# A change to a kernel

A Trainium2 kernel in raw Bass. Each change is traced through the code before it is run; then its result is given, and at the end why.

## The inputs

From the reference program:

~~~python
kernel_name = 'mk_lm_tower_d1_tok_ids1024_r4_ac8eb6'
~~~

The reference program's inputs, by name, type and shape:

~~~text
x: int32 [2, 2048]
L0_tok_emb: float32 [8000, 256]
L0_tok_wq: float32 [256, 256]
L0_tok_bq: float32 [256]
L0_tok_wk: float32 [256, 256]
L0_tok_bk: float32 [256]
L0_tok_wv: float32 [256, 256]
L0_tok_bv: float32 [256]
L0_tok_wo: float32 [256, 256]
L0_tok_bo: float32 [256]
L0_attn_f_in_w: float32 [1024, 256]
L0_attn_f_conv_w: float32 [512, 4]
L0_attn_f_conv_b: float32 [512]
L0_attn_f_xproj_w: float32 [48, 512]
L0_attn_f_dt_w: float32 [512, 16]
L0_attn_f_dt_b: float32 [512]
L0_attn_f_A_log: float32 [512, 16]
L0_attn_f_D: float32 [512]
L0_attn_f_out_w: float32 [256, 512]
L0_attn_b_in_w: float32 [1024, 256]
L0_attn_b_conv_w: float32 [512, 4]
L0_attn_b_conv_b: float32 [512]
L0_attn_b_xproj_w: float32 [48, 512]
L0_attn_b_dt_w: float32 [512, 16]
L0_attn_b_dt_b: float32 [512]
L0_attn_b_A_log: float32 [512, 16]
L0_attn_b_D: float32 [512]
L0_attn_b_out_w: float32 [256, 512]
L0_ffn_U1: float32 [256, 64]
L0_ffn_V1: float32 [64, 1024]
L0_ffn_b1: float32 [1024]
L0_ffn_U2: float32 [1024, 64]
L0_ffn_V2: float32 [64, 256]
L0_ffn_b2: float32 [256]
~~~

## The kernel

This version passes the check below. Parts that the changes do not touch are left out, as marked.

~~~python
import concourse.bass as bass
from concourse import mybir
from contextlib import ExitStack, contextmanager
import numpy as np
FP32 = mybir.dt.float32
BF16 = mybir.dt.bfloat16
I32 = mybir.dt.int32
U32 = mybir.dt.uint32
ALU = mybir.AluOpType
ACT = mybir.ActivationFunctionType
AX = mybir.AxisListType
P = 128
B, S, D = 2, 2048, 256
T = B * S
VOCAB = 8000
H, DK = 16, 16
HG = 4
G = B * H // HG
PARTS = 3
Q_PART = [0, 0, 1, 1, 0, 2, 1]
K_PART = [0, 1, 0, 1, 2, 0, 2]
KQ = DK * len(Q_PART)
KQM = KQ + PARTS
CH = 512
NC = S // CH
NT = S // P
KD = D // P
VW = 32
LN_EPS = 1e-5
DI, DS, DC, R = 512, 16, 4, 16
ND = DI // P
X_DT, X_B, X_C, X_DT2 = 0, 32, 64, 96
XPW = X_DT2 + R
FF, RK = 1024, 64
TWO_BF16_ONES = float(np.array([0x3F803F80], np.uint32).view(np.float32)[0])
ONE = 1
@contextmanager
def semaphores(nc):
    taken = []
    def sem(name, start=ONE):
        taken.append(nc.alloc_semaphore(name=name))
        if start:
            nc.sync.sem_inc(taken[-1], start)
        return taken[-1]
    yield sem
    nc.clear_and_free_semaphores(taken)
    nc.all_engine_barrier()
def identity(pool, tile, cleared, done):
    pool.memset(tile, 0.0).then_inc(cleared, 1)
    pool.wait_ge(cleared, ONE + 1)
    pool.affine_select(out=tile, in_=tile, compare_op=ALU.not_equal, fill=1.0, base=0,
                       pattern=[[-1, tile.shape[1]]], channel_multiplier=1).then_inc(done, 1)
def embed_and_project(nc, sem, x, emb, weights, biases, q_scr, k_scr, v_all):
    with ExitStack() as ctx:
        def sb(name, shape, dt):
            return ctx.enter_context(nc.sbuf_tensor(name, shape, dt))
        def pb(name, shape, dt):
            return ctx.enter_context(nc.psum_tensor(name, shape, dt))
        ident = sb("p_ident", [P, P], FP32)
# ... lines 60 to 62 left out
        NI = T // P
# ... lines 64 to 89 left out
        def chunks(eng):
            with eng.Fori(0, B) as b:
                with eng.Fori(0, NC // 2) as j:
                    for buf in range(2):
                        yield b, j * 2 + buf, b * NC + j * 2 + buf, buf
        with nc.Block() as block:
# ... lines 96 to 114 left out
            def _(pool):
                identity(nc.gpsimd, ident[:, :], cleared, ident_ok)
                for b, c, n, buf in chunks(pool):
                    pool.wait_ge(rows_free, ONE + n + 1)
                    pool.wait_ge(ids_ok, ONE + 1)
                    nc.gpsimd.tensor_copy(ids_c[:, buf], ids_t[:, bass.ds(n * 4, 4)]).then_inc(ids_copied, 1)
                    pool.wait_ge(ids_copied, ONE + n + 1)
                    pool.nop(nofuse=True)
                    for t in range(4):
                        nc.gpsimd.indirect_dma_start(
                            rows[:, buf, t], None, emb,
                            bass.IndirectOffsetOnAxis(ids_c[:, buf, t:t + 1], 0)).then_inc(rows_in[buf], 16)
# ... lines 127 to 160 left out
            def _(act):
                act.wait_ge(w_in, ONE + 96)
                for b, c, n, buf in chunks(act):
                    act.wait_ge(ht_ps, ONE + n + 1)
                    nc.scalar.activation(hT[:, buf], ps_t[:, :, :], ACT.Copy).then_inc(ht_ok, 1)
                    for a in range(2):
                        act.wait_ge(mm_done[a], ONE + n + 1)
                        act.wait_ge(parts_ok[a], ONE + n)
                        for m in range(KD):
                            nc.scalar.activation(full[a][:, m], ps_qk[a][:, m], ACT.Identity,
                                                 bias=b_col[a][:, m:m + 1]).then_inc(full_ok[a], 1)
            @block.vector
            def _(dve):
                dve.wait_ge(ids_in, ONE + 16)
                nc.vector.tensor_copy(ids_f[:, 0], ids_i[:, :]).then_inc(ids_step, 1)
                dve.wait_ge(ids_step, ONE + 1)
                nc.vector.tensor_scalar(ids_f[:, 1], ids_f[:, 0], 0.0, float(VOCAB), ALU.is_lt, ALU.mult).then_inc(ids_step, 1)
                dve.wait_ge(ids_step, ONE + 2)
                nc.vector.tensor_tensor(ids_f[:, 2], ids_f[:, 0], ids_f[:, 1], ALU.add).then_inc(ids_step, 1)
# ... lines 180 to 184 left out
                for b, c, n, buf in chunks(dve):
# ... lines 186 to 205 left out
                    last.then_inc(v_ok, 1)
def weight_transposes(nc, sem, sb, ident, banks, dirs, win_scr, xp_scr, dtw_scr, ow_scr):
    win = sb("w_in", [P, 2, 2 * DI // P, D], FP32)
    xp = sb("w_xp", [R + 2 * DS, 2, DI], FP32)
# ... lines 210 to 231 left out
    def load(eng):
        for z, w in enumerate(dirs):
            eng.dma_start(win[:, z], w["in_w"].rearrange("(m p) k -> p m k", p=P)).then_inc(loaded, 16)
            eng.dma_start(xp[:, z], w["xproj_w"]).then_inc(loaded, 16)
            eng.dma_start(dtw[:, z], w["dt_w"].rearrange("(k p) r -> p k r", p=P)).then_inc(loaded, 16)
            eng.dma_start(ow[:, z], w["out_w"].rearrange("(m p) k -> p m k", p=P)).then_inc(loaded, 16)
    def clear():
        nc.gpsimd.memset(xp_t[:, :, :, :], 0.0).then_inc(pads_ok, 1)
    def transpose(pe, i):
        src, rows, cols, _ = blocks[i]
        if i == 0:
            pe.wait_ge(loaded, ONE + 8 * 16)
        if i >= len(banks):
            pe.wait_ge(copied, ONE + i - len(banks) + 1)
        nc.tensor.transpose(banks[i % len(banks)][0:cols, 0:rows], src, ident[0:rows, 0:rows]).then_inc(transposed, 1)
    def copy(act, i):
        _, rows, cols, dsts = blocks[i]
        if i == 0:
            act.wait_ge(pads_ok, ONE + 1)
        act.wait_ge(transposed, ONE + i + 1)
        for dst, a, b in dsts:
            last = nc.scalar.activation(dst, banks[i % len(banks)][0:cols, a:b], ACT.Copy)
        last.then_inc(copied, 1)
    def store(eng):
        eng.wait_ge(copied, ONE + len(blocks))
        for z in range(2):
            eng.dma_start(win_scr[z].rearrange("(k p) m -> p k m", p=P), win_t[:, z]).then_inc(stored, 16)
            eng.dma_start(xp_scr[z], xp_t[:, z]).then_inc(stored, 16)
            eng.dma_start(dtw_scr[z], dtw_t[:, z]).then_inc(stored, 16)
            eng.dma_start(ow_scr[z], ow_t[:, z]).then_inc(stored, 16)
    return load, clear, transpose, copy, store, len(blocks), copied, stored
def attention(nc, sem, q_scr, k_scr, v_all, o_scr, weights):
    with ExitStack() as ctx:
        def sb(name, shape, dt):
            return ctx.enter_context(nc.sbuf_tensor(name, shape, dt))
        def pb(name, shape, dt):
            return ctx.enter_context(nc.psum_tensor(name, shape, dt))
# ... lines 269 to 273 left out
        ident = sb("a_ident", [P, P], BF16)
        NM = HG * NC
# ... lines 276 to 302 left out
        BLK = NM * NC
        AHEAD = 2
        NEG = 15
        ITEMS = BLK + 1
        def item(i):
            return i if i < NEG else i + 1
        def bank(i):
            return ps_m[:, item(i) % 3]
        ps_n = ps_m[0:PARTS * NM, NEG % 3].bitcast(BF16)[:, 0:P]
        def groups(eng, body):
            with eng.Fori(0, (G - 2) // 2) as i:
                for buf in range(2):
                    body(i * 2 + buf, buf, False)
            body(G - 2, 0, False)
            body(G - 1, 1, True)
        def groups_first(eng, body):
            body(0, 0, True, False)
            with eng.Fori(0, (G - 2) // 2) as i:
                body(i * 2 + 1, 1, False, False)
                body(i * 2 + 2, 0, False, False)
            body(G - 1, 1, False, True)
        with nc.Block() as block:
# ... lines 325 to 339 left out
                def store_neg(m, buf, c):
                    sp.wait_ge(neg_t, ONE + m + 1)
                    for i in range(PARTS):
                        dst = q_st[KQ + i:KQ + i + 1, buf, bass.ds(c, 1)].rearrange("a c h (s n) -> a (c h s) n", n=P)
                        sp.dma_start(dst, neg_rows[i * NM:(i + 1) * NM, :]).then_inc(neg_in, 16)
                    sp.wait_ge(neg_in, ONE + 16 * PARTS * (m + 1))
                    sp.nop(nofuse=True)
# ... lines 347 to 354 left out
                def store_out(g, c):
                    sp.wait_ge(o_copied, ONE + g * NC + c + 1)
                    for h in range(HG):
                        sp.dma_start(o_scr[bass.ds(g, 1), h, :, bass.ds(c * CH, CH)].rearrange("g r s -> (g r) s"),
                                     o_sb[h * VW:h * VW + DK + 1, :]).then_inc(o_stored, 16)
                def body(g, buf, last):
                    with sp.Fori(1, NC) as c:
                        store_neg(g * NC + c, buf, c)
                        store_out(g, c - 1)
                    if not last:
                        store_neg(g * NC + NC, 1 - buf, 0)
                    store_out(g, NC - 1)
                    if not last:
                        if not (isinstance(g, int) and g == G - 2):
                            sp.wait_ge(scored, ONE + (g + 1) * NC * NT * 2)
                            load(g + 2, buf)
# ... lines 371 to 373 left out
            def _(pool):
# ... lines 375 to 379 left out
                pool.wait_ge(a_ident_ok, ONE + 1)
                nc.gpsimd.tensor_copy(ident32[:, :], ident[:, :]).then_inc(ident32_ok, 1)
                w_clear()
                def stage_v(g, buf):
                    pool.nop(nofuse=True)
                    nc.gpsimd.tensor_copy(
                        v_st[:, buf, :, :, 0:DK],
                        v_all.rearrange("p b g t (h d) -> p (b g) t h d", d=DK)[:, bass.ds(g, 1)]
                        .rearrange("p g t h d -> p (g t) h d")).then_inc(v_staged, 1)
# ... lines 389 to 404 left out
                def body(g, buf, last):
                    if not last:
                        pool.wait_ge(pv_done, ONE + g * NC * NT)
                        pool.nop(nofuse=True)
                        stage_v(g + 1, 1 - buf)
                    with pool.Fori(AHEAD, NC if last else NC + AHEAD) as c:
                        split(g * NC + c)
                groups(pool, body)
            @block.tensor
            def _(pe):
                def max_blocks(m, buf, c, first, end, loads=None):
                    for i in range(first, end):
                        h, st, tc = i // 16, i // 4 % 4, i % 4
# ... lines 418 to 428 left out
                        nc.tensor.matmul(bank(i), q_st[0:KQ, buf, bass.ds(c, 1), h, st * P:(st + 1) * P].rearrange("p c n -> p (c n)"),
                                         k_st[0:KQ, buf, h, tc * CH:(tc + 1) * CH],
                                         start=True, stop=True).then_inc(m_scored, 1)
                def transpose_neg(m, read):
                    pe.wait_ge(neg_split, ONE + m + 1)
                    pe.wait_ge(m_maxed, ONE + read)
                    pe.nop(nofuse=True)
                    nc.tensor.transpose(ps_n, neg_parts[:, :, :].rearrange("p a m -> p (a m)"),
                                        ident[:, :]).then_inc(neg_ps, 1)
                def values(buf, t):
                    for h in range(HG):
                        last = nc.tensor.matmul(ps_o[h * VW:(h + 1) * VW, :], v_st[:, buf, t, h],
                                                probs[:, t % 2, h], start=t == 0, stop=t == NT - 1)
                    last.then_inc(pv_done, 1)
# ... lines 443 to 446 left out
                    def maximum():
                        nonlocal taken
                        if m_buf is not None:
                            loads = 16 * len(Q_PART) * (g + (3 if buf else 2)) if m_buf != buf else None
                            max_blocks(e + AHEAD, m_buf, m_c, taken, taken + 1, loads)
                            taken += 1
# ... lines 453 to 477 left out
                PER_BLOCK = 2
                W_BLOCKS = w_count // PER_BLOCK
# ... lines 480 to 506 left out
            def _(act):
                def copy_neg(m):
                    act.wait_ge(neg_ps, ONE + m + 1)
                    act.wait_ge(neg_in, ONE + 16 * PARTS * m)
                    nc.scalar.activation(neg_rows[:, :], ps_n, ACT.Copy).then_inc(neg_t, 1)
                def copy_out(e):
                    act.wait_ge(pv_done, ONE + NT * e)
                    act.wait_ge(o_stored, ONE + 16 * HG * (e - 1))
                    nc.scalar.activation(o_sb[:, :], ps_o[:, :], ACT.Copy).then_inc(o_copied, 1)
                def chunk(g, c, first, with_neg):
                    e = g * NC + c
                    for t in range(NT):
                        if t >= 1 or not first:
                            act.wait_ge(pv_done, ONE + e * NT + t - 1)
                        for half in range(2):
# ... lines 522 to 524 left out
                            nc.scalar.activation(probs[:, t % 2, 2 * half:2 * half + 2], ps_s[half][:, :, :], ACT.Exp,
                                                 scale=float(DK) ** -0.5).then_inc(exped, 1)
                        if t == 0 and not first:
                            copy_out(e)
# ... lines 529 to 534 left out
                def body(g, buf, first, last):
                    chunk(g, 0, first, True)
                    with act.Fori(1, NC - 1 if last else NC) as c:
                        chunk(g, c, False, True)
                    if last:
                        chunk(g, NC - 1, False, False)
# ... lines 541 to 544 left out
            def _(dve):
                def maxima(m):
                    for i in range(BLK):
                        dve.wait_ge(m_scored, ONE + m * BLK + i + 1)
                        if i == 0:
                            dve.wait_ge(neg_ok, ONE + m)
                        nc.vector.reduce_max(mx[:, i // NC, i % NC:i % NC + 1], bank(i), AX.X).then_inc(m_maxed, 1)
                    dve.wait_ge(m_maxed, ONE + m * BLK + BLK + 2)
                    dve.wait_ge(neg_split, ONE + m)
                    nc.vector.reduce_max(neg[:, :], mx[:, :, :], AX.X, negate=True).then_inc(neg_ok, 1)
                for buf in range(2):
                    nc.vector.memset(k_st[96:128, buf].rearrange("p h s -> p (h s)").bitcast(FP32),
# ... lines 557 to 563 left out
        last = nc.vector.bn_stats(stats[:, t], h[:, t])
# ... lines 565 to 568 left out
        last = nc.vector.bn_aggr(mv[:, t], stats[:, t])
# ... lines 570 to 574 left out
        last = nc.vector.tensor_scalar(xn[:, t], h[:, t], mv[:, t, 0:1], rstd[:, t:t + 1], ALU.subtract, ALU.mult)
    last.then_inc(xn_ok, 1)
def batch_chunks(eng):
    with eng.Fori(0, B) as b:
        with eng.Fori(0, NC // 2) as j:
            for buf in range(2):
                yield b, j * 2 + buf, b * NC + j * 2 + buf, buf
def in_steps(eng, begin, finish):
    chunks = T // CH
    begin(0, 0)
    with eng.Fori(0, chunks // 2 - 1) as i:
        for buf in (1, 0):
            n = 2 * i + 2 - buf
            begin(n, buf)
            finish(n - 1, 1 - buf)
    begin(chunks - 1, 1)
    finish(chunks - 2, 0)
    finish(chunks - 1, 1)
def attention_out(nc, sem, o_scr, inv_scr, wo, bo, h_scr, xn_scr):
    with ExitStack() as ctx:
        def sb(name, shape, dt):
            return ctx.enter_context(nc.sbuf_tensor(name, shape, dt))
        def pb(name, shape, dt):
            return ctx.enter_context(nc.psum_tensor(name, shape, dt))
        ident = sb("o_ident", [P, P], FP32)
# ... lines 600 to 622 left out
        with nc.Block() as block:
# ... lines 624 to 642 left out
            def _(pool):
                identity(nc.gpsimd, ident[:, :], cleared, ident_ok)
                nc.gpsimd.memset(eps[:, :], LN_EPS).then_inc(eps_ok, 1)
# ... lines 646 to 649 left out
                def transposes(n, buf):
                    pe.wait_ge(xn_ok, ONE + n + 1)
                    pe.wait_ge(t_ok, ONE + n - buf)
                    for t in range(4):
                        for k in range(KD):
                            last = nc.tensor.transpose(ps_t[:, buf, k, t * P:(t + 1) * P], xn[:, buf, t, k * P:(k + 1) * P],
                                                       ident[:, :])
                    last.then_inc(t_ps, 1)
                def project(n, buf):
                    pe.wait_ge(on_ok, ONE + n + 1)
                    pe.wait_ge(h_ok, ONE + n - buf)
                    for t in range(4):
                        for k in range(KD):
                            last = nc.tensor.matmul(ps_h[:, buf, t], o_n[:, buf, k, t * P:(t + 1) * P], w[:, k],
                                                    start=k == 0, stop=k == KD - 1)
                    last.then_inc(h_ps, 1)
                in_steps(pe, project, transposes)
            @block.scalar
            def _(act):
# ... lines 669 to 676 left out
                for b, c, n, buf in batch_chunks(act):
# ... lines 678 to 680 left out
                    act.wait_ge(x_stored[buf], ONE + (n - buf) * 8)
                    nc.scalar.activation(xt[:, buf], ps_t[:, buf], ACT.Copy).then_inc(t_ok, 1)
                    act.dma_start(h_scr[bass.ds(n * 4, 4)].rearrange("t p d -> p t d"), h[:, buf]).then_inc(h_stored[buf], 16)
                    act.wait_ge(t_ok, ONE + n + 1)
# ... lines 685 to 690 left out
            def _(dve):
                def scale(n, buf):
                    dve.wait_ge(in_ok[buf], ONE + (n - buf) * 32 + 64)
                    dve.wait_ge(h_ps, ONE + n - buf)
                    nc.vector.tensor_tensor(o_n[:, buf], o_in[:, buf], inv[:, buf], ALU.mult).then_inc(on_ok, 1)
                def norm(n, buf):
                    dve.wait_ge(h_ps, ONE + n + 1)
                    dve.wait_ge(h_stored[buf], ONE + (n - buf) * 8)
                    nc.vector.tensor_tensor(h[:, buf], ps_h[:, buf], bias[:, None, :].to_broadcast([P, 4, D]),
                                            ALU.add).then_inc(h_ok, 1)
                    dve.wait_ge(h_ok, ONE + n + 1)
                    dve.wait_ge(t_ps, ONE + n - buf)
                    normalize(nc, dve, h[:, buf], stats, mv, std[:, :], rstd[:, :], xn[:, buf], (step, mv_ok, std_ok, xn_ok), n)
# ... lines 704 to 707 left out
NX = 2
NA = 2
TILES = ND * DS
NTB = CH // P
NDA, NHS, NG, NBU = 5, 8, 4, 3
LAG = 4
CQ = 2
CAP = 20.0
def mamba(nc, sem, dirs, win_scr, xp_scr, dtw_scr, xn_scr, y_scr, c_scr):
    with ExitStack() as ctx:
        def sb(name, shape, dt):
            return ctx.enter_context(nc.sbuf_tensor("m_" + name, shape, dt))
        def pb(name, shape, dt):
            return ctx.enter_context(nc.psum_tensor("m_" + name, shape, dt))
        def s_(name):
            return sem("m_" + name, 0)
        STEPS = 2 * B * NC
        LAST = STEPS * TILES
        def where(s):
            z, b, p = s // (B * NC), s // NC % B, s % NC
            return z, b, p, (NC - 1 - p if z else p)
        ident = sb("ident", [P, P], FP32)
        win = sb("win", [P, KD, 2 * DI], FP32)
        wxp = sb("wxp", [P, 2, ND, XPW], FP32)
        wdt = sb("wdt", [XPW, 2, DI], FP32)
        conv_w = sb("conv_w", [P, 2, ND, DC], FP32)
        cols = sb("cols", [P, 2, 3, ND], FP32)
        a_cur = sb("a_cur", [P, 2, ND, DS], FP32)
        taps = sb("taps", [P, 2, ND, DC, P], FP32)
        skips = sb("skips", [P, 2, ND, P], FP32)
        xn = sb("xn", [P, 2, KD, CH], FP32)
        xh = sb("xh", [P, ND, CH], FP32)
        halo = sb("halo", [P, ND, DC - 1], FP32)
        xc = sb("xc", [P, 2, ND, CH], FP32)
        zs = sb("zs", [P, 2, NTB, DI], FP32)
        ysb = sb("ysb", [P, ND, CH], FP32)
        proj = sb("proj", [XPW, 2, CH], FP32)
        bt = sb("bt", [P, 2, NTB, DS], FP32)
        delta = sb("delta", [P, 2, ND, CH], FP32)
        du = sb("du", [P, ND, CH], FP32)
        dut = sb("dut", [P, 2, NTB, DI], FP32)
        cb = sb("cb", [P, 2, CQ, CH], FP32)
# ... lines 750 to 754 left out
        ps_y = pb("ps_y", [P, ND, CH], FP32)
        ps_x = pb("ps_x", [P, NX, CH], FP32)
        ps_a = pb("ps_a", [P, NA, CH], FP32)
        cleared, ident_ok = sem("m_cleared"), sem("m_ident_ok")
        w_in, win_in, xn_in = s_("w_in"), s_("win_in"), [s_("xn_in0"), s_("xn_in1")]
        taps_ok, a_exp, a_ok = s_("taps_ok"), s_("a_exp"), s_("a_ok")
        filled, taken, conved = s_("filled"), s_("taken"), s_("conved")
        z_ok, x_ok, delta_ok, du_ok = s_("z_ok"), s_("x_ok"), s_("delta_ok"), s_("du_ok")
        capped, e_ok, ln_ok, halo_ok = s_("capped"), s_("e_ok"), s_("ln_ok"), s_("halo_ok")
        c_out, c_in = s_("c_out"), [s_("c_in0"), s_("c_in1")]
        bt_ok, da_ok, bu_ps, h_ok, carry_ok = s_("bt_ok"), s_("da_ok"), s_("bu_ps"), s_("h_ok"), s_("carry_ok")
        g_ok, summed, y_ok = s_("g_ok"), s_("summed"), s_("y_ok")
        stored = s_("stored")
        XH, CONV, YT, PROJ, BT, DELTA, Z, DUT = 0, 4, 8, 12, 13, 14, 18, 22
        FILLS = 26
        sequence = [*range(XH, YT), *range(PROJ, Z), *range(YT, PROJ), Z, *range(DUT, DUT + NTB), *range(Z + 1, DUT)]
        order = [(u, j) for u in range(STEPS + 2) for j in sequence
                 if (2 <= u if YT <= j < PROJ else u < STEPS)]
        by_act = [(u, j) for u, j in order if not (CONV <= j < YT or DELTA <= j < Z)]
        number = {x: f for f, x in enumerate(order)}
        takes = {x: f + 1 for f, x in enumerate(by_act)}
        def evacuated(eng, f):
            u, j = order[f]
            if CONV <= j < YT:
                eng.wait_ge(conved, u * ND + j - CONV + 1)
            elif DELTA <= j < Z:
                eng.wait_ge(delta_ok, u * ND + j - DELTA + 1)
            else:
                eng.wait_ge(taken, takes[u, j])
        parts = {j: KD if j < CONV or Z <= j < DUT else DC if j < YT else ND if j == PROJ else 1 for j in sequence}
        PE_FROM = {0: XH, 2: XH + 1, 4: XH + 2, 6: XH + 3,
                   8: CONV, 12: CONV + 1, 16: CONV + 2, 20: CONV + 3,
                   28: PROJ, 33: BT, 34: DELTA, 40: DELTA + 2,
                   44: YT, 45: YT + 1, 46: YT + 2, 47: YT + 3, 48: Z,
                   50: DUT, 51: DUT + 1, 52: DUT + 2, 53: DUT + 3, 54: Z + 1, 56: Z + 2, 58: Z + 3}
        PE_AT = {k + part: (j, part) for k, j in PE_FROM.items() for part in range(parts[j])}
        SKIP_AT = 5
        SILU, SOFTPLUS = FILLS, FILLS + 1
        ACT_AT = {5: XH, 7: XH + 1, 9: XH + 2, 11: XH + 3,
                  27: SILU, 35: PROJ, 37: BT, 39: SOFTPLUS, 45: SOFTPLUS + 1,
                  48: YT, 49: YT + 1, 50: YT + 2, 51: YT + 3, 53: Z,
                  54: DUT, 55: DUT + 1, 56: DUT + 2, 57: DUT + 3, 59: Z + 1, 61: Z + 2, 63: Z + 3}
        JOIN = FILLS
        DVE_AT = {11: CONV, 15: CONV + 1, 19: CONV + 2, 23: CONV + 3,
                  34: DELTA, 35: DELTA + 1, 37: JOIN, 38: JOIN + 1,
                  40: DELTA + 2, 41: DELTA + 3, 43: JOIN + 2, 44: JOIN + 3}
        DU_AT = 44
        GATE_AT = 2
        with nc.Block() as block:
            @block.sync
            def _(sp):
                def load_xn(s):
                    z, b, p, c = where(s)
                    if s >= 2:
                        sp.wait_ge(filled, number[s - 2, Z + NTB - 1] + 1)
                    sp.dma_start(xn[:, s % 2], xn_scr[b, :, c * CH:(c + 1) * CH].rearrange("(k p) s -> p k s", p=P)
                                 ).then_inc(xn_in[s % 2], 16)
                def load_win(z):
                    if z:
                        sp.wait_ge(filled, number[STEPS // 2 - 1, Z + NTB - 1] + 1)
                    for half in range(2):
                        sp.dma_start(win[:, :, half * DI:(half + 1) * DI],
                                     win_scr[z][:, half * DI:(half + 1) * DI].rearrange("(k p) m -> p k m", p=P)).then_inc(win_in, 16)
                def store_c(s):
                    sp.wait_ge(taken, takes[s, PROJ])
                    sp.dma_start(c_scr[s % 2], proj[X_C:X_C + DS, s % 2]).then_inc(c_out, 16)
                def load_c(s, h):
                    n = s * (DS // CQ) + h
                    if n >= 2:
                        sp.wait_ge(g_ok, (n - 1) * CQ * ND)
                    if h == 0:
                        sp.wait_ge(c_out, 16 * (s + 1))
                    sp.dma_start(cb[:, n % 2], c_scr[s % 2, h * CQ:(h + 1) * CQ].partition_broadcast(P)).then_inc(c_in[n % 2], 16)
                def store_y(s):
                    z, b, p, c = where(s)
                    sp.wait_ge(taken, takes[s + 2, YT + ND - 1])
                    sp.dma_start(y_scr[z][b, :, c * CH:(c + 1) * CH].rearrange("(k p) s -> p k s", p=P), ysb[:, :]).then_inc(stored, 16)
                load_xn(0)
                load_win(0)
                for z, w in enumerate(dirs):
                    sp.dma_start(conv_w[:, z], w["conv_w"].rearrange("(k p) c -> p k c", p=P)).then_inc(w_in, 16)
                    for i, name in enumerate(("conv_b", "dt_b", "D")):
                        sp.dma_start(cols[:, z, i], w[name].rearrange("(k p) -> p k", p=P),
                                     allow_slow_non_contiguous=True).then_inc(w_in, 16)
                    sp.dma_start(a_cur[:, z], w["A_log"].rearrange("(k p) n -> p k n", p=P)).then_inc(w_in, 16)
                    sp.dma_start(wxp[:, z], xp_scr[z]).then_inc(w_in, 16)
# ... lines 841 to 862 left out
            def _(pool):
                identity(nc.gpsimd, ident[:, :], cleared, ident_ok)
                def make_du(s):
                    pool.wait_ge(delta_ok, (s + 1) * ND)
                    pool.wait_ge(x_ok, s + 1)
                    if s:
                        pool.wait_ge(filled, number[s - 1, DUT + NTB - 1] + 1)
                    for dt in range(ND):
                        last = nc.gpsimd.tensor_tensor(du[:, dt], delta[:, s % 2, dt], xc[:, s % 2, dt], ALU.mult)
                    last.then_inc(du_ok, 1)
                make_du(0)
                for t in range(LAST):
# ... lines 875 to 881 left out
                    pool.wait_ge(h_ok, t + 1)
                    nc.gpsimd.tensor_tensor(g[:, t % NG], hs[:, t % NHS], cb[:, quarter % 2, n % CQ], ALU.mult).then_inc(g_ok, 1)
                    if k == DU_AT and s + 1 < STEPS:
                        make_du(s + 1)
            @block.tensor
            def _(pe):
                def fill(s, j, part):
# ... lines 889 to 899 left out
                    elif Z <= j < DUT:
                        tb = j - Z
                        last = nc.tensor.matmul(bank, xn[:, q, part, tb * P:(tb + 1) * P], win[:, part, DI:2 * DI], start=first, stop=final)
                    elif YT <= j < PROJ:
                        dt = j - YT
                        if dt == 0:
                            pe.wait_ge(y_ok, (s - 1) * ND)
                        for tb in range(NTB):
                            last = nc.tensor.transpose(bank[:, tb * P:(tb + 1) * P], zs[:, q, tb, dt * P:(dt + 1) * P], ident[:, :])
                    elif j < YT:
                        dt = j - CONV
                        if dt == 0 and first:
                            pe.wait_ge(taps_ok, 2 * z + 1)
                            pe.wait_ge(taken, takes[s, XH + ND - 1])
                        back = part
                        here, there = (slice(0, CH - back), slice(back, CH)) if z else (slice(back, CH), slice(0, CH - back))
                        last = nc.tensor.matmul(bank[:, here], taps[:, z, dt, DC - 1 - back], xh[:, dt, there],
                                                start=first, stop=final and p == 0)
                        for tap in range(DC - 1 if p and final else 0):
                            back = DC - 1 - tap
                            here, there = (slice(CH - back, CH), slice(0, back)) if z else (slice(0, back), slice(DC - 1 - back, DC - 1))
                            last = nc.tensor.matmul(bank[:, here], taps[:, z, dt, tap], halo[:, dt, there],
                                                    start=False, stop=tap == DC - 2)
                    elif j == PROJ:
                        if first:
                            pe.wait_ge(x_ok, s + 1)
                        last = nc.tensor.matmul(bank[0:XPW], wxp[:, z, part], xc[:, q, part], start=first, stop=final)
                    elif j == BT:
                        pe.wait_ge(taken, takes[s, PROJ])
                        for tb in range(NTB):
                            last = nc.tensor.transpose(bank[:, tb * DS:(tb + 1) * DS], proj[X_B:X_B + DS, q, tb * P:(tb + 1) * P],
# ... lines 931 to 943 left out
                def inject(t):
                    s, k = divmod(t, TILES)
                    n, i = divmod(k, ND)
                    pe.wait_ge(bt_ok, (s * DS + n + 1) * NTB)
                    if t >= NX:
                        pe.wait_ge(h_ok, t - NX + 1)
                    for tb in range(NTB):
                        last = nc.tensor.transpose(ps_x[:, t % NX, tb * P:(tb + 1) * P],
                                                   bu[:, (s * DS + n) % NBU, tb, i * P:(i + 1) * P], ident[:, :])
                    last.then_inc(bu_ps, 1)
                def add(t):
                    s, k = divmod(t, TILES)
                    n, i = divmod(k, ND)
                    if n == 0 and s:
                        pe.wait_ge(y_ok, (s - 1) * ND + i + 1)
                    pe.wait_ge(g_ok, t + 1)
                    for tb in range(NTB):
                        last = nc.tensor.matmul(ps_y[:, i, tb * P:(tb + 1) * P], g[:, t % NG, tb * P:(tb + 1) * P], ident[:, :],
                                                is_transpose=True, start=n == 0 and tb == 0,
                                                stop=n == DS - 1 and tb == NTB - 1)
                    last.then_inc(summed, 1)
                    if n == SKIP_AT:
                        for tb in range(NTB):
                            nc.tensor.matmul(ps_y[:, i, tb * P:(tb + 1) * P], xc[:, s % 2, i, tb * P:(tb + 1) * P], skips[:, where(s)[0], i],
                                             start=False, stop=False)
                pe.wait_ge(w_in, 16 * 16)
                pe.wait_ge(ident_ok, ONE + 1)
                pe.wait_ge(taps_ok, 2)
                for j in sequence:
                    if (0, j) in number:
                        for part in range(parts[j]):
                            fill(0, j, part)
                for t in range(LAST + LAG):
                    s, k = divmod(t, TILES)
                    if t < LAST:
                        inject(t)
                    if t >= LAG:
# ... lines 981 to 988 left out
            def _(act):
                def take(s, j):
# ... lines 991 to 993 left out
                    if j == XH and s:
                        act.wait_ge(filled, number[s - 1, CONV + ND - 1] + 1)
                        if p:
                            act.wait_ge(taken, takes[s - 1, XH + ND - 1])
                            nc.scalar.activation(halo[:, :, :], xh[:, :, 0:DC - 1] if z else xh[:, :, CH - (DC - 1):CH], ACT.Copy
                                                 ).then_inc(halo_ok, 1)
                            act.wait_ge(halo_ok, s // NC * (NC - 1) + p)
                    act.wait_ge(filled, f + 1)
                    if j < CONV:
                        nc.scalar.activation(xh[:, j], bank, ACT.Copy).then_inc(taken, 1)
                    elif j < PROJ:
                        if j == YT and s > 2:
                            act.wait_ge(stored, 16 * (s - 2))
                        nc.scalar.activation(ysb[:, j - YT], bank, ACT.Copy).then_inc(taken, 1)
                    elif j == PROJ:
                        if s >= 2:
                            act.wait_ge(c_out, 16 * (s - 1))
                        nc.scalar.activation(proj[:, q], bank[0:XPW], ACT.Copy).then_inc(taken, 1)
                    elif j == BT:
                        nc.scalar.activation(bt[:, q].rearrange("p t n -> p (t n)"), bank[:, 0:NTB * DS], ACT.Copy).then_inc(taken, 1)
                    elif j < DUT:
                        nc.scalar.activation(zs[:, q, j - Z], bank, ACT.Copy).then_inc(taken, 1)
                    else:
                        nc.scalar.activation(dut[:, q, j - DUT], bank, ACT.Copy).then_inc(taken, 1)
                def silu_x(s):
                    act.wait_ge(conved, (s + 1) * ND)
                    nc.scalar.activation(xc[:, s % 2], xc[:, s % 2], ACT.Silu).then_inc(x_ok, 1)
                def silu_z(s):
                    act.wait_ge(taken, takes[s, Z + NTB - 1])
                    nc.scalar.activation(zs[:, s % 2], zs[:, s % 2], ACT.Silu).then_inc(z_ok, 1)
                def softplus(s, half):
                    dts = slice(half * 2, half * 2 + 2)
                    act.wait_ge(capped, s * ND + half * 2 + 2)
                    nc.scalar.activation(delta[:, s % 2, dts], delta[:, s % 2, dts], ACT.Exp).then_inc(e_ok, 1)
                    act.wait_ge(e_ok, s * 2 + half + 1)
                    nc.scalar.activation(delta[:, s % 2, dts], delta[:, s % 2, dts], ACT.Ln, bias=1.0).then_inc(ln_ok, 1)
                def stage_a(s, j):
                    if j == SILU:
                        if s < STEPS:
                            silu_x(s)
                        if s:
                            silu_z(s - 1)
                        nc.scalar.preload_act_table_set("natural_log_exp_and_others")
                    elif j >= SOFTPLUS:
                        if s < STEPS:
                            softplus(s, j - SOFTPLUS)
                    elif (s, j) in number:
                        take(s, j)
                act.wait_ge(w_in, 16 * 16)
                nc.scalar.activation(a_cur[:, :], a_cur[:, :], ACT.Exp).then_inc(a_exp, 1)
                act.wait_ge(a_exp, 1)
                nc.scalar.activation(a_cur[:, :], a_cur[:, :], ACT.Copy, scale=-1.0).then_inc(a_ok, 1)
                for k in sorted(ACT_AT):
                    stage_a(0, ACT_AT[k])
                def turn(m, tb):
                    s, n = divmod(m, DS)
                    if n == 0:
                        act.wait_ge(taken, takes[s, DUT + tb])
                    if m >= NBU:
                        act.wait_ge(bu_ps, (m - NBU + 1) * ND)
                    nc.scalar.activation(bu[:, m % NBU, tb], dut[:, s % 2, tb], ACT.Copy, scale=bt[:, s % 2, tb, n:n + 1]).then_inc(bt_ok, 1)
                act.wait_ge(a_ok, 1)
                for tb in range(NTB):
                    turn(0, tb)
                for t in range(LAST):
                    s, k = divmod(t, TILES)
                    n, i = divmod(k, ND)
                    z, q = where(s)[0], s % 2
                    if k == 0:
                        act.wait_ge(delta_ok, (s + 1) * ND)
                    if s * DS + n + 1 < STEPS * DS:
                        turn(s * DS + n + 1, i)
                    if t >= NDA:
                        act.wait_ge(h_ok, t - NDA + 1)
                    nc.scalar.activation(da[:, t % NDA], delta[:, q, i], ACT.Exp, scale=a_cur[:, z, i, n:n + 1]).then_inc(da_ok, 1)
                    if k in ACT_AT:
                        stage_a(s + 1, ACT_AT[k])
                for j in range(YT, PROJ):
                    take(STEPS + 1, j)
            @block.vector
            def _(dve):
                def take_conv(s, j):
                    z, b, p, c = where(s)
                    q, f = s % 2, number[s, j]
                    if s >= 2 and j == CONV:
                        dve.wait_ge(summed, (s - 1) * TILES)
                    dve.wait_ge(filled, f + 1)
                    nc.vector.tensor_scalar(xc[:, q, j - CONV], ps_a[:, f % NA], cols[:, z, 0, j - CONV:j - CONV + 1], None, ALU.add
                                            ).then_inc(conved, 1)
                def cap(s, dt):
                    q, f = s % 2, number[s, DELTA + dt]
                    if s >= 2 and dt == 0:
                        dve.wait_ge(du_ok, s - 1)
                    dve.wait_ge(filled, f + 1)
                    nc.vector.tensor_scalar(delta[:, q, dt], ps_a[:, f % NA], cols[:, where(s)[0], 1, dt:dt + 1], CAP, ALU.add, ALU.min
                                            ).then_inc(capped, 1)
                def join(s, dt):
                    q, f = s % 2, number[s, DELTA + dt]
                    dve.wait_ge(ln_ok, s * 2 + dt // 2 + 1)
                    nc.vector.scalar_tensor_tensor(out=delta[:, q, dt], in0=ps_a[:, f % NA], scalar=cols[:, where(s)[0], 1, dt:dt + 1],
                                                   in1=delta[:, q, dt], op0=ALU.add, op1=ALU.max).then_inc(delta_ok, 1)
                def stage_a(s, j):
                    if j >= JOIN:
                        join(s, j - JOIN)
                    elif j >= DELTA:
                        cap(s, j - DELTA)
                    else:
                        take_conv(s, j)
                def gate(s, i):
                    dve.wait_ge(z_ok, s + 1)
                    dve.wait_ge(summed, s * TILES + (DS - 1) * ND + i + 1)
                    gated = zs[:, s % 2, :, i * P:(i + 1) * P]
                    nc.vector.tensor_tensor(gated, ps_y[:, i].rearrange("p (t d) -> p t d", d=P), gated, ALU.mult).then_inc(y_ok, 1)
                dve.wait_ge(w_in, 16 * 16)
                dve.wait_ge(ident_ok, ONE + 1)
                for z in range(2):
                    for dt in range(ND):
                        for tap in range(DC):
                            last = nc.vector.tensor_scalar(taps[:, z, dt, tap], ident[:, :], conv_w[:, z, dt, tap:tap + 1], None, ALU.mult)
                    last.then_inc(taps_ok, 1)
                    for dt in range(ND):
                        last = nc.vector.tensor_scalar(skips[:, z, dt], ident[:, :], cols[:, z, 2, dt:dt + 1], None, ALU.mult)
                    last.then_inc(taps_ok, 1)
                for k in sorted(DVE_AT):
                    stage_a(0, DVE_AT[k])
                for t in range(LAST):
                    s, k = divmod(t, TILES)
                    z, b, p, c = where(s)
                    n, i = divmod(k, ND)
                    rev = slice(None, None, -1) if z else slice(None)
                    end = 0 if z else CH - 1
                    if t >= NHS:
                        dve.wait_ge(g_ok, t - NHS + 1)
                    if p and i == 0:
# ... lines 1128 to 1130 left out
                    nc.vector.tensor_tensor_scan(hs[:, t % NHS, rev], da[:, t % NDA, rev], ps_x[:, t % NX, rev],
                                                 carry[:, n, i:i + 1] if p else 0.0, ALU.mult, ALU.add).then_inc(h_ok, 1)
                    if i == ND - 1 and p < NC - 1:
                        first = t % NHS - (ND - 1)
# ... lines 1135 to 1142 left out
def mamba_out_and_ffn(nc, sem, y_scr, ow_scr, h_scr, u1, v1, b1, u2, v2, b2, out):
    NF = FF // P
    NY = 2 * DI // P
    NCH = T // CH
    with ExitStack() as ctx:
        def sb(name, shape, dt):
            return ctx.enter_context(nc.sbuf_tensor("ffn_" + name, shape, dt))
        def pb(name, shape, dt):
            return ctx.enter_context(nc.psum_tensor("ffn_" + name, shape, dt))
        ident = sb("ident", [P, P], FP32)
# ... lines 1153 to 1174 left out
        ps_pq = pb("ps_pq", [RK, CH], FP32)
        def s_(name, start=ONE):
            return sem("ffn_" + name, start)
        w_in, cleared, ident_ok, eps_ok = s_("w_in"), s_("cleared"), s_("ident_ok"), s_("eps_ok")
# ... lines 1179 to 1186 left out
        def chunks(eng, body):
            with eng.Fori(0, NCH // 2 - 1) as i:
                for buf in range(2):
                    body(2 * i + buf, buf, False)
            body(NCH - 2, 0, False)
            body(NCH - 1, 1, True)
        with nc.Block() as block:
            @block.sync
            def _(sp):
                for z in range(2):
                    sp.dma_start(wo[:, z * ND:(z + 1) * ND], ow_scr[z]).then_inc(wo_in, 16)
                for b, c, n, buf in batch_chunks(sp):
                    sp.wait_ge(h_ps, ONE + n - buf)
                    sp.wait_ge(hb_ok, ONE + n - buf)
                    for z in range(2):
                        sp.dma_start(y[:, buf, z * ND:(z + 1) * ND],
                                     y_scr[z, bass.ds(b, 1), :, bass.ds(c * CH, CH)].rearrange("b (k p) s -> p (b k) s", p=P)
                                     ).then_inc(y_in[buf], 16)
                    sp.dma_start(h[:, buf], h_scr[bass.ds(n * 4, 4)].rearrange("t p d -> p t d")).then_inc(y_in[buf], 16)
            @block.gpsimd
            def _(pool):
                identity(nc.gpsimd, ident[:, :], cleared, ident_ok)
                nc.gpsimd.memset(eps[:, :], LN_EPS).then_inc(eps_ok, 1)
            @block.tensor
            def _(pe):
                def project(n, buf):
                    pe.wait_ge(y_in[buf], ONE + (n - buf) * 24 + 48)
                    pe.wait_ge(h_ok, ONE + n)
                    for t in range(4):
                        for k in range(NY):
                            last = nc.tensor.matmul(ps_h[:, t], y[:, buf, k, t * P:(t + 1) * P], wo[:, k],
                                                    start=k == 0, stop=k == NY - 1)
                    last.then_inc(h_ps, 1)
                def transposes(n, buf):
                    pe.wait_ge(xn_ok, ONE + n + 1)
                    pe.wait_ge(t_ok, ONE + n)
                    for t in range(4):
                        for k in range(KD):
                            last = nc.tensor.transpose(ps_t[:, k, t * P:(t + 1) * P], xn[:, buf, t, k * P:(k + 1) * P], ident[:, :])
                    last.then_inc(t_ps, 1)
# ... lines 1227 to 1236 left out
                    def down(k):
                        pe.wait_ge(g_ok, ONE + n * NF + k + 3)
                        return nc.tensor.matmul(ps_pq[:, :], wu2[:, k], hid[:, buf, k], start=k == 0, stop=k == NF - 1)
# ... lines 1240 to 1261 left out
            def _(act):
                def root(n):
                    act.wait_ge(mv_ok, ONE + n + 1)
                    nc.scalar.activation(std[:, :], mv[:, :, 1], ACT.Sqrt, bias=eps[:, :]).then_inc(std_ok, 1)
                def copy_t(n):
                    act.wait_ge(t_ps, ONE + n + 1)
                    nc.scalar.activation(xt[:, :, :], ps_t[:, :, :], ACT.Copy).then_inc(t_ok, 1)
                def body(n, buf, last_chunk):
                    act.wait_ge(p_ps, ONE + n + 1)
                    nc.scalar.activation(pt[:, :], ps_pq[:, :], ACT.Copy).then_inc(p_ok, 1)
                    for m in range(NF):
                        if m == ROOT_AT and not last_chunk:
# ... lines 1274 to 1277 left out
                    act.wait_ge(q_ps, ONE + n + 1)
                    nc.scalar.activation(qt[:, :], ps_pq[:, :], ACT.Copy).then_inc(q_ok, 1)
                    if not last_chunk:
                        copy_t(n + 1)
                    act.wait_ge(res_ok, ONE + n + 1)
                    act.dma_start(out[bass.ds(n * 4, 4)].rearrange("t p d -> p t d"), res[:, buf]).then_inc(stored[buf], 16)
                ROOT_AT = 3
                act.dma_start(bias2[:, :], b2.partition_broadcast(P)).then_inc(w_in, 16)
                act.dma_start(wu1[:, :, :], u1.rearrange("(k p) r -> p k r", p=P)).then_inc(w_in, 16)
                act.dma_start(bias1[:, :], b1.rearrange("(k p) -> p k", p=P), allow_slow_non_contiguous=True).then_inc(w_in, 16)
                act.dma_start(wv1[:, :], v1).then_inc(w_in, 16)
                act.dma_start(wu2[:, :, :], u2.rearrange("(k p) r -> p k r", p=P)).then_inc(w_in, 16)
# ... lines 1290 to 1300 left out
                def norm(n, buf):
                    dve.wait_ge(h_ps, ONE + n + 1)
                    dve.wait_ge(y_in[buf], ONE + (n - buf) * 24 + 48)
                    nc.vector.tensor_tensor(h[:, buf], ps_h[:, :, :], h[:, buf], ALU.add).then_inc(h_ok, 1)
                    dve.wait_ge(h_ok, ONE + n + 1)
                    normalize(nc, dve, h[:, buf], stats, mv, std[:, :], rstd[:, :], xn[:, buf], (step, mv_ok, std_ok, xn_ok), n)
                    dve.wait_ge(stored[buf], ONE + (n - buf) * 8)
                    nc.vector.tensor_tensor(res[:, buf], h[:, buf], bias2[:, None, :].to_broadcast([P, 4, D]),
                                            ALU.add).then_inc(hb_ok, 1)
                def finish(n, buf):
                    dve.wait_ge(hb_ok, ONE + n + 1)
                    dve.wait_ge(o_ps, ONE + n + 1)
                    nc.vector.tensor_tensor(res[:, buf], ps_h[:, :, :], res[:, buf], ALU.add).then_inc(res_ok, 1)
                def body(n, buf, last_chunk):
                    if not last_chunk:
                        norm(n + 1, 1 - buf)
                    finish(n, buf)
# ... lines 1318 to 1320 left out
def lm_tower(nc, a, out):
    def scratch(name, shape, dt):
        return nc.dram_tensor(name, shape, dt, kind="Internal").ap()
# ... lines 1324 to 1337 left out
    with nc.sbuf_tensor("v_all", [P, B, H // HG, NT, HG * DK], FP32) as v_all:
# ... lines 1339 to 1351 left out
def kernel(**inputs):
# ... lines 1353 to 1356 left out
    for name, value in inputs.items():
        value = np.ascontiguousarray(value)
        arrays[f"in_{name}_dram"] = value
        args[name] = nc.dram_tensor(f"in_{name}_dram", value.shape, mybir.dt.from_np(value.dtype), kind="ExternalInput").ap()
    out = nc.dram_tensor("out_0_dram", (B, S, D), FP32, kind="ExternalOutput").ap()
# ... lines 1362 to 1365 left out
~~~

## The check

Each version is built for the chip and then run in the instruction-level simulator with its race detector on. The run must end, and the outputs must be finite and agree with the reference within bounds. A version can fail by a data race, a semaphore race, a deadlock, NaN or inf, wrong values, a read of memory that it has not written, or a refusal by the build. The simulator fills memory that was never written with NaN and refuses most reads of bytes that still belong to an earlier tile.

## Change 1, to the kernel above

~~~diff
--- before.py
+++ after.py
@@ -734,7 +734,7 @@
         cols = sb("cols", [P, 2, 3, ND], FP32)
         a_cur = sb("a_cur", [P, 2, ND, DS], FP32)
         taps = sb("taps", [P, 2, ND, DC, P], FP32)
-        skips = sb("skips", [P, 2, ND, P], FP32)
+        skip = sb("skip", [P, 2, CH], FP32)
         xn = sb("xn", [P, 2, KD, CH], FP32)
         xh = sb("xh", [P, ND, CH], FP32)
         halo = sb("halo", [P, ND, DC - 1], FP32)
@@ -765,9 +765,10 @@
         bt_ok, da_ok, bu_ps, h_ok, carry_ok = s_("bt_ok"), s_("da_ok"), s_("bu_ps"), s_("h_ok"), s_("carry_ok")
         g_ok, summed, y_ok = s_("g_ok"), s_("summed"), s_("y_ok")
         stored = s_("stored")
+        skip_ok, skipped = s_("skip_ok"), s_("skipped")
         XH, CONV, YT, PROJ, BT, DELTA, Z, DUT = 0, 4, 8, 12, 13, 14, 18, 22
         FILLS = 26
-        sequence = [*range(XH, YT), *range(PROJ, Z), *range(YT, PROJ), Z, *range(DUT, DUT + NTB), *range(Z + 1, DUT)]
+        sequence = [*range(XH, YT), *range(PROJ, Z), *range(YT, PROJ), Z, Z + 1, *range(DUT, DUT + NTB), Z + 2, Z + 3]
         order = [(u, j) for u in range(STEPS + 2) for j in sequence
                  if (2 <= u if YT <= j < PROJ else u < STEPS)]
         by_act = [(u, j) for u, j in order if not (CONV <= j < YT or DELTA <= j < Z)]
@@ -784,21 +785,22 @@
         parts = {j: KD if j < CONV or Z <= j < DUT else DC if j < YT else ND if j == PROJ else 1 for j in sequence}
         PE_FROM = {0: XH, 2: XH + 1, 4: XH + 2, 6: XH + 3,
                    8: CONV, 12: CONV + 1, 16: CONV + 2, 20: CONV + 3,
-                   28: PROJ, 33: BT, 34: DELTA, 40: DELTA + 2,
-                   44: YT, 45: YT + 1, 46: YT + 2, 47: YT + 3, 48: Z,
-                   50: DUT, 51: DUT + 1, 52: DUT + 2, 53: DUT + 3, 54: Z + 1, 56: Z + 2, 58: Z + 3}
+                   28: PROJ, 33: BT, 36: DELTA, 41: DELTA + 2,
+                   44: YT, 45: YT + 1, 46: YT + 2, 47: YT + 3, 48: Z, 50: Z + 1,
+                   52: DUT, 53: DUT + 1, 54: DUT + 2, 55: DUT + 3, 56: Z + 2, 58: Z + 3}
         PE_AT = {k + part: (j, part) for k, j in PE_FROM.items() for part in range(parts[j])}
-        SKIP_AT = 5
+        SKIP_AT = 10
+        SCALE_AT = 36
         SILU, SOFTPLUS = FILLS, FILLS + 1
         ACT_AT = {5: XH, 7: XH + 1, 9: XH + 2, 11: XH + 3,
-                  27: SILU, 35: PROJ, 37: BT, 39: SOFTPLUS, 45: SOFTPLUS + 1,
-                  48: YT, 49: YT + 1, 50: YT + 2, 51: YT + 3, 53: Z,
-                  54: DUT, 55: DUT + 1, 56: DUT + 2, 57: DUT + 3, 59: Z + 1, 61: Z + 2, 63: Z + 3}
+                  27: SILU, 35: PROJ, 37: BT, 40: SOFTPLUS, 46: SOFTPLUS + 1,
+                  48: YT, 49: YT + 1, 50: YT + 2, 51: YT + 3, 53: Z, 55: Z + 1,
+                  56: DUT, 57: DUT + 1, 58: DUT + 2, 59: DUT + 3, 61: Z + 2, 63: Z + 3}
         JOIN = FILLS
         DVE_AT = {11: CONV, 15: CONV + 1, 19: CONV + 2, 23: CONV + 3,
-                  34: DELTA, 35: DELTA + 1, 37: JOIN, 38: JOIN + 1,
-                  40: DELTA + 2, 41: DELTA + 3, 43: JOIN + 2, 44: JOIN + 3}
-        DU_AT = 44
+                  36: DELTA, 37: DELTA + 1, 39: JOIN, 40: JOIN + 1,
+                  41: DELTA + 2, 42: DELTA + 3, 45: JOIN + 2, 46: JOIN + 3}
+        DU_AT = 46
         GATE_AT = 2
         with nc.Block() as block:
             @block.sync
@@ -909,7 +911,7 @@
                     elif j < YT:
                         dt = j - CONV
                         if dt == 0 and first:
-                            pe.wait_ge(taps_ok, 2 * z + 1)
+                            pe.wait_ge(taps_ok, z + 1)
                             pe.wait_ge(taken, takes[s, XH + ND - 1])
                         back = part
                         here, there = (slice(0, CH - back), slice(back, CH)) if z else (slice(back, CH), slice(0, CH - back))
@@ -963,9 +965,11 @@
                                                 stop=n == DS - 1 and tb == NTB - 1)
                     last.then_inc(summed, 1)
                     if n == SKIP_AT:
+                        pe.wait_ge(skip_ok, s * ND + i + 1)
                         for tb in range(NTB):
-                            nc.tensor.matmul(ps_y[:, i, tb * P:(tb + 1) * P], xc[:, s % 2, i, tb * P:(tb + 1) * P], skips[:, where(s)[0], i],
-                                             start=False, stop=False)
+                            last = nc.tensor.matmul(ps_y[:, i, tb * P:(tb + 1) * P], skip[:, i % 2, tb * P:(tb + 1) * P], ident[:, :],
+                                                    is_transpose=True, start=False, stop=False)
+                        last.then_inc(skipped, 1)
                 pe.wait_ge(w_in, 16 * 16)
                 pe.wait_ge(ident_ok, ONE + 1)
                 pe.wait_ge(taps_ok, 2)
@@ -1045,6 +1049,10 @@
                 nc.scalar.activation(a_cur[:, :], a_cur[:, :], ACT.Copy, scale=-1.0).then_inc(a_ok, 1)
                 for k in sorted(ACT_AT):
                     stage_a(0, ACT_AT[k])
+                def scale_skip(s, i):
+                    if s * ND + i >= 2:
+                        act.wait_ge(skipped, s * ND + i - 1)
+                    nc.scalar.activation(skip[:, i % 2], xc[:, s % 2, i], ACT.Copy, scale=cols[:, where(s)[0], 2, i:i + 1]).then_inc(skip_ok, 1)
                 def turn(m, tb):
                     s, n = divmod(m, DS)
                     if n == 0:
@@ -1066,6 +1074,8 @@
                     if t >= NDA:
                         act.wait_ge(h_ok, t - NDA + 1)
                     nc.scalar.activation(da[:, t % NDA], delta[:, q, i], ACT.Exp, scale=a_cur[:, z, i, n:n + 1]).then_inc(da_ok, 1)
+                    if SCALE_AT <= k < SCALE_AT + ND:
+                        scale_skip(s, k - SCALE_AT)
                     if k in ACT_AT:
                         stage_a(s + 1, ACT_AT[k])
                 for j in range(YT, PROJ):
@@ -1110,9 +1120,6 @@
                     for dt in range(ND):
                         for tap in range(DC):
                             last = nc.vector.tensor_scalar(taps[:, z, dt, tap], ident[:, :], conv_w[:, z, dt, tap:tap + 1], None, ALU.mult)
-                    last.then_inc(taps_ok, 1)
-                    for dt in range(ND):
-                        last = nc.vector.tensor_scalar(skips[:, z, dt], ident[:, :], cols[:, z, 2, dt:dt + 1], None, ALU.mult)
                     last.then_inc(taps_ok, 1)
                 for k in sorted(DVE_AT):
                     stage_a(0, DVE_AT[k])
~~~

### Trace

1. Hunks in order.
 - `skips` [P,2,ND,P] becomes `skip` [P,2,CH], both FP32 in SBUF. Per partition the old is 2·4·128·4 = 4096 bytes, the new 2·512·4 = 4096.
 - New semaphores `skip_ok` and `skipped`, made by `s_`, so starting at 0.
 - `sequence` puts Z+1 before the DUT fills, which renumbers `number`, `takes` and the `ps_a` slots (f % 2).
 - `PE_FROM`, `ACT_AT`, `DVE_AT` and `DU_AT` shift. `SKIP_AT` goes from 5 to 10, and `SCALE_AT = 36` is new.
 - The CONV wait on `taps_ok` becomes `z + 1`.
 - PE `add`: waits on `skip_ok`, transposes `skip[:, i % 2]` into `ps_y`, increments `skipped`.
 - ACT: `scale_skip` writes `skip[:, i % 2]`, waits on `skipped`, and is called at k = 36..39.
 - DVE: the `skips` build and one `taps_ok` increment per z go.

2. Taps count. After the removal, DVE's remaining line `last.then_inc(taps_ok, 1)` runs once per z, giving 1 and then 2. `pe.wait_ge(taps_ok, z + 1)` asks 1 or 2. The untouched `pe.wait_ge(taps_ok, 2)` before the prologue is met by the second increment, which DVE reaches after only `w_in` and `ident_ok`. All taps are then ready, and the counts close.

3. Value of the skip term. The old product gave out[time, d] = xc[d, time]·D[d]. The new one writes `skip` = xc·D by an ACT Copy with a per-partition `scale=cols[:, z, 2, i:i + 1]`, then transposes it with `ident`. The destination slice and the `is_transpose=True, start=False` form are those of the `g` transposes, and fp32 is kept. Is the sum still inside the group? n = 10 lies after `start` at n = 0 and before `stop` at n = 15. The term is the same, so no value fault arises here.

4. Lifetimes. `cols` is loaded under `act.wait_ge(w_in, 16 * 16)`. `xc[:, q]` is next overwritten by `take_conv(s+2, CONV)`, which waits `summed >= (s+1)*TILES`. That is later than PE's wait on every `skip_ok` of step s, and so later than ACT's read of `xc`. ACT's own earlier Silu write is covered through `x_ok`, PROJ, DELTA and `delta_ok`, which ACT awaits at k = 0. PE reads `skip` only after `pe.wait_ge(skip_ok, s * ND + i + 1)`. Those bytes are ordered.

5. Prologue order. `by_act` now has Z, Z+1, DUT..DUT+3, Z+2, Z+3. Sorted `ACT_AT` gives 53: Z, 55: Z+1, 56..59: DUT.., 61: Z+2, 63: Z+3, the same order. DVE takes DELTA, DELTA+1, JOIN, JOIN+1, DELTA+2, DELTA+3, JOIN+2, JOIN+3. With two `ps_a` slots, DELTA and DELTA+1 are joined before DELTA+2 needs a slot. The prologue order agrees. `make_du(0)` waits only `delta_ok` and `x_ok` there.

6. The two-slot `skip` ring, s = 0. TILES = 4·16 = 64.
 - ACT t = 36: `scale_skip(0, 0)`; 0 >= 2 is false, no wait, slot 0, `skip_ok` = 1.
 - ACT t = 37: `scale_skip(0, 1)`; no wait, slot 1, `skip_ok` = 2.
 - ACT t = 38: `scale_skip(0, 2)`; 2 >= 2, so `act.wait_ge(skipped, s * ND + i - 1)` asks `skipped >= 1`.
 - `skipped` rises only in `add` under `if n == SKIP_AT`. With n = 10 the first such tile is t = 40.
 Question: can PE finish `add(40)` while ACT stands at t = 38?

7. PE's side. The loop runs `for t in range(LAST + LAG)` with LAG = 4; `inject(t)` is printed first, then `if t >= LAG:`. The body of that branch is left out, but the printed loop bound and LAG mean `add` trails by four, so tile 40 belongs to PE turn 44. In turn 44 `inject(44)` runs first: n = 11, and `pe.wait_ge(bt_ok, (s * DS + n + 1) * NTB)` asks 12·4 = 48.

8. Who brings `bt_ok` to 48? Each `turn` adds 1. The four `turn(0, tb)` calls give 4, then ACT turn t calls `turn(n + 1, i)`. At t = 38, n = 9 and i = 2, so `turn(10, 2)` has been issued before the stop: 4 + 39 = 43 increments. Number 48 comes from `turn(11, 3)` at ACT t = 43. ACT's stream cannot pass its wait at t = 38, so PE stops no later than `inject(44)`. PE may stop earlier: `inject(43)`, n = 10, asks 44, which `turn(10, 3)` at ACT t = 39 supplies.

9. A second path that does not depend on the hidden branch's place in PE's loop. `add(40)` has `pe.wait_ge(g_ok, t + 1)`, that is 41. Pool's product 40 has `pool.wait_ge(h_ok, t + 1)`, that is 41. Scan 40 on DVE reads `da[:, 40 % NDA]`, which ACT writes at t = 40, after the wait at t = 38. The wait on `da_ok` would be in lines left out (1128 to 1130), but the printed data dependence runs the same way. The ring closes: ACT 38 awaits PE add 40, which awaits Pool 40, DVE 40, ACT 40. `SCALE_AT` needs four scalings at tiles 36 to 39 with two slots, while the first slot is freed only by tile 40.

10. Could another increment free ACT? `skipped` is incremented in one printed place, starts at 0 and has no clear in the loop. None does, so the block is certain on every schedule, already in step s = 0.

11. Remaining shifts, u >= 2. YT at PE 44 reuses the slot of DELTA+2, released by `delta_ok` from JOIN+2, now at DVE 45, formerly 43. If the hidden call to DVE's `stage_a` follows scan 45, that scan needs `inject(45)`, which comes after PE's turn 44: possibly a second cycle. `fill`'s own waits and the call sites are partly left out. This would only appear at s = 1 or later, beyond step 6's stop.

12. Anything earlier than the stop? Up to tile 38 of step 0, the new accesses are the two unwaited `skip` writes into fresh slots and the shifted fills through k = 38. Those fills wait on counters derived from `order`. `skip` takes exactly the bytes of `skips`, and ACT may read SBUF with a per-partition scale. No build refusal or race shows in the printed lines.

13. Forecast: a hang. ACT waits at t = 38 for `skipped >= 1`, PE needs ACT's `turn(11, 3)` from t = 43 before the first increment, and Pool and DVE starve behind them. The possible YT/JOIN cycle ranks second, being later and resting on hidden lines.

Verdict before the run: it deadlocks (chance of passing: 2 in 100).

### Result

The version deadlocked.

~~~text
DeadlockException: Deadlock detected!
simulate(): machine quiescent with 18 timeline(s) still parked — deadlock:
  core 0 I-10219: parked on SemWait { wait: SyncWait { sync_type: semaphore, id: 128, ant_name: Some("m_g_ok"), wait_mode: sem_ge_imm, wait_value: Some(40), wait_reg: None }, receive_overhead_ns: 0 }
  core 0 I-10702: parked on SemWait { wait: SyncWait { sync_type: semaphore, id: 126, ant_name: Some("m_h_ok"), wait_mode: sem_ge_imm, wait_value: Some(40), wait_reg: None }, receive_overhead_ns: 35 }
  core 0 I-14458: parked on SemWait { wait: SyncWait { sync_type: semaphore, id: 123, ant_name: Some("m_bt_ok"), wait_mode: sem_ge_imm, wait_value: Some(44), wait_reg: None }, receive_overhead_ns: 12 }
  core 0 I-27654: parked on SemWait { wait: SyncWait { sync_type: semaphore, id: 133, ant_name: Some("m_skipped"), wait_mode: sem_ge_imm, wait_value: Some(1), wait_reg: None }, receive_overhead_ns: 8 }
[cut]
~~~

## Trying a fix

Steps 6 to 9 found it: `m_skipped` 1 is ACT's wait at tile 38, `m_bt_ok` 44 PE's in `inject(43)`, `m_g_ok` and `m_h_ok` 40 the starved followers. Scalings 2 and 3 must follow PE's first `add`s. Step 11's likely YT/JOIN cycle needs mending too.

~~~diff
--- before.py
+++ after.py
@@ -790,6 +790,6 @@
                    52: DUT, 53: DUT + 1, 54: DUT + 2, 55: DUT + 3, 56: Z + 2, 58: Z + 3}
         PE_AT = {k + part: (j, part) for k, j in PE_FROM.items() for part in range(parts[j])}
-        SKIP_AT = 10
-        SCALE_AT = 36
+        SKIP_AT = 5
+        SCALE_AT = {16: 0, 17: 1, 24: 2, 25: 3}
         SILU, SOFTPLUS = FILLS, FILLS + 1
         ACT_AT = {5: XH, 7: XH + 1, 9: XH + 2, 11: XH + 3,
@@ -800,5 +800,5 @@
         DVE_AT = {11: CONV, 15: CONV + 1, 19: CONV + 2, 23: CONV + 3,
                   36: DELTA, 37: DELTA + 1, 39: JOIN, 40: JOIN + 1,
-                  41: DELTA + 2, 42: DELTA + 3, 45: JOIN + 2, 46: JOIN + 3}
+                  41: DELTA + 2, 42: DELTA + 3, 43: JOIN + 2, 44: JOIN + 3}
         DU_AT = 46
         GATE_AT = 2
@@ -1075,6 +1075,6 @@
                         act.wait_ge(h_ok, t - NDA + 1)
                     nc.scalar.activation(da[:, t % NDA], delta[:, q, i], ACT.Exp, scale=a_cur[:, z, i, n:n + 1]).then_inc(da_ok, 1)
-                    if SCALE_AT <= k < SCALE_AT + ND:
-                        scale_skip(s, k - SCALE_AT)
+                    if k in SCALE_AT:
+                        scale_skip(s, SCALE_AT[k])
                     if k in ACT_AT:
                         stage_a(s + 1, ACT_AT[k])
~~~

Tiles 20 and 21 free the slots in PE turns 24 and 25, whose `bt_ok` 28 ACT supplies at tile 23; ACT waits only at 24 and 25, ahead of PE turns 26 and 27. No printed fill starts in turns 24 to 27. JOIN+2 at 43 precedes YT at 44, and `SOFTPLUS + 1` at ACT 46 needs only `h_ok` 42. SBUF use is unchanged. The left-out fill calls remain the main risk. Chance of passing: 85 in 100.

The patched version passed the check.

The run confirms the simulator's completion, not a chip's. The patch cures the ring, but returns `SKIP_AT` to 5, and ACT now awaits PE at tiles 24 and 25. The `JOIN` hunk guesses at left-out calls and was not tested alone. `inject(43)` is wrong: `inject(40)` already asks 44. "waits only at 24 and 25" omits the waits at 16 and 17 from s = 1; "needs only `h_ok` 42" omits `capped` and `bu_ps`.

## Why change 1 failed

The rule comes from the code: a wait cannot precede, in one queue, work that its increment needs. The Trainium skill's ScalarE queue is strict FIFO, so a chip would hang too. Before the change, `skips` was built once on DVE ahead of the tile loop, so ACT had no slot to wait for and PE's skip matmul had no wait of its own on ACT's tiles.

The trace in hindsight. Steps 6 and 8 decided it. Step 8's bound of `inject(44)` holds but is loose: by tile 38 ACT has issued 4 + 39 = 43 turns, and `inject(40)`, n = 10, already asks 44, so PE stops there. Step 7 placed `add` in PE's turn through a left-out body; step 9's data path did not need that, though its `da_ok` wait is not printed. Step 11's possible YT/JOIN cycle is untested: the failing run stopped first, and the patched version moves `JOIN + 2` to 43, so it lacks that arrangement.

To carry over. When a scaled operand gets a small slot ring filled ahead by an in-order engine, compare the tile at which the producer first waits for a freed slot with the tile that frees it, and check whether that freeing needs later work of the same producer.
